# Order of key scoring and position scoring in the tensor engine's per-slot loop

A Trainium2 kernel in raw Bass, reviewed for correctness before it was run.

## The reference

~~~python
import numpy as np
import jax
import jax.numpy as jnp
def _softmax(x, axis=-1):
    return jax.nn.softmax(x, axis=axis)
def _gelu(x):
    return jax.nn.gelu(x, approximate=True)
def _silu(x):
    return jax.nn.silu(x)
def _sigmoid(x):
    return jax.nn.sigmoid(x)
def _layernorm(x, axis=-1, eps=1e-05):
    m = jnp.mean(x, axis=axis, keepdims=True)
    v = jnp.var(x, axis=axis, keepdims=True)
    return (x - m) / jnp.sqrt(v + eps)
def _scatter_add(tgt, idx, src, axis=0):
    return tgt.at[idx].add(src)
def _segment_sum(src, seg, n):
    return jax.ops.segment_sum(src, seg, n)
kernel_name = 'mk_early_fusion_embed_d1_tok_img512_r4_3cd7f2'
def setup_inputs(seed: int=0):
    np.random.seed(seed)
    _w = jnp.asarray
    def _rec_inputs():
        import jax
        import jax.numpy as jnp
        _rk = jax.random.key(seed)
        x = -0.000356955 + 1 * jax.random.normal(jax.random.fold_in(_rk, 1), (8, 3, 224, 224), jnp.float32)
        x_txt = jax.random.randint(jax.random.fold_in(_rk, 51), (8, 512), 0, 12564, jnp.int32)
        return (x, x_txt)
    x, x_txt = _rec_inputs()
    def _L0_tok_setup():
        import jax, jax.numpy as jnp
        import numpy as np
        key = jax.random.key(seed)
        k1, k2, k3 = jax.random.split(key, 3)
        B, C, H, W = (128, 3, 224, 224)
        E, p = (128, 16)
        K = C * p * p
        img = jax.random.normal(k1, (B, C, H, W), dtype=jnp.float32)
        w = jax.random.normal(k2, (E, K), dtype=jnp.float32) * (1.0 / np.sqrt(K))
        b = jax.random.normal(k3, (E,), dtype=jnp.float32)
        return {'img': img, 'w': w, 'b': b, 'patch_size': p}
    _L0_tok_all = _L0_tok_setup()
    _L0_tok_in = {k: v for k, v in _L0_tok_all.items() if k in ('w', 'b')}
    del _L0_tok_all
    def _L0_txt_setup():
        import jax, jax.numpy as jnp
        import numpy as np
        VOCAB = 50257
        D_MODEL = 128
        B, S = (4, 1024)
        key = jax.random.key(seed)
        k_ids, k_w = jax.random.split(key)
        token_ids = jax.random.randint(k_ids, (B, S), 0, VOCAB, dtype=jnp.int64 if jax.config.jax_enable_x64 else jnp.int32)
        w = jax.random.truncated_normal(k_w, -3.0, 3.0, (VOCAB, D_MODEL), dtype=jnp.float32)
        return {'token_ids': token_ids, 'w': w}
    _L0_txt_all = _L0_txt_setup()
    _L0_txt_in = {k: v for k, v in _L0_txt_all.items() if k in ('w',)}
    del _L0_txt_all
    def _L0_attn_setup():
        import jax, jax.numpy as jnp
        import numpy as np
        DIM = 128
        HEADS = 8
        HEAD_DIM = DIM // HEADS
        def sinusoidal_pe(length, d_model):
            pos = jnp.arange(length, dtype=jnp.float32)[:, None]
            div = jnp.exp(jnp.arange(0, d_model, 2, dtype=jnp.float32) * (-jnp.log(jnp.float32(10000.0)) / d_model))
            ang = pos * div
            return jnp.stack([jnp.sin(ang), jnp.cos(ang)], axis=-1).reshape(length, d_model)
        def relative_shift(pos_score):
            B, H, N, M = pos_score.shape
            padded = jnp.pad(pos_score, ((0, 0), (0, 0), (0, 0), (1, 0)))
            padded = padded.reshape(B, H, M + 1, N)
            return padded[:, :, 1:].reshape(B, H, N, M)
        key = jax.random.key(seed)
        ks = jax.random.split(key, 7)
        B, N = (8, 256)
        s = lambda fan: 1.0 / np.sqrt(fan)
        x = jax.random.normal(ks[0], (B, N, DIM), dtype=jnp.float32)
        Wqkv = jax.random.normal(ks[1], (DIM, 3 * DIM), dtype=jnp.float32) * s(DIM)
        Wpos = jax.random.normal(ks[2], (DIM, DIM), dtype=jnp.float32) * s(DIM)
        xav = np.sqrt(6.0 / (HEADS + HEAD_DIM))
        u_bias = jax.random.uniform(ks[3], (HEADS, HEAD_DIM), dtype=jnp.float32, minval=-xav, maxval=xav)
        v_bias = jax.random.uniform(ks[4], (HEADS, HEAD_DIM), dtype=jnp.float32, minval=-xav, maxval=xav)
        Wproj = jax.random.normal(ks[5], (DIM, DIM), dtype=jnp.float32) * s(DIM)
        bproj = jax.random.normal(ks[6], (DIM,), dtype=jnp.float32) * 0.01
        return {'x': x, 'Wqkv': Wqkv, 'Wpos': Wpos, 'u_bias': u_bias, 'v_bias': v_bias, 'Wproj': Wproj, 'bproj': bproj}
    _L0_attn_all = _L0_attn_setup()
    _L0_attn_in = {k: v for k, v in _L0_attn_all.items() if k in ('Wqkv', 'Wpos', 'u_bias', 'v_bias', 'Wproj', 'bproj')}
    del _L0_attn_all
    def _L0_ffn_setup():
        import jax, jax.numpy as jnp
        import numpy as np
        def _haar_dwt2(x):
            a = x[:, ::2, ::2]
            b = x[:, ::2, 1::2]
            c = x[:, 1::2, ::2]
            d = x[:, 1::2, 1::2]
            ll = (a + b + c + d) * 0.5
            lh = (a + b - c - d) * 0.5
            hl = (a - b + c - d) * 0.5
            hh = (a - b - c + d) * 0.5
            return (ll, lh, hl, hh)
        def _haar_idwt2(ll, lh, hl, hh):
            a = (ll + lh + hl + hh) * 0.5
            b = (ll + lh - hl - hh) * 0.5
            c = (ll - lh + hl - hh) * 0.5
            d = (ll - lh - hl + hh) * 0.5
            B, H2, W2 = ll.shape
            out = jnp.zeros((B, 2 * H2, 2 * W2), ll.dtype)
            out = out.at[:, ::2, ::2].set(a)
            out = out.at[:, ::2, 1::2].set(b)
            out = out.at[:, 1::2, ::2].set(c)
            out = out.at[:, 1::2, 1::2].set(d)
            return out
        def _interp_linear_last(x, m):
            n = x.shape[-1]
            pos = jnp.linspace(0.0, 1.0, m, dtype=x.dtype) * (n - 1)
            i0 = jnp.clip(jnp.floor(pos).astype(jnp.int32), 0, n - 2)
            w = pos - i0.astype(x.dtype)
            return x[..., i0] * (1.0 - w) + x[..., i0 + 1] * w
        key = jax.random.key(seed)
        k0, k1, k2 = jax.random.split(key, 3)
        b, f, c, hidden = (128, 64, 128, 512)
        x = jax.random.normal(k0, (b, f, c), dtype=jnp.float32)
        fc1_w = jax.random.normal(k1, (hidden, c), dtype=jnp.float32) * 0.02
        fc1_b = jnp.zeros((hidden,), dtype=jnp.float32)
        fc2_w = jax.random.normal(k2, (c // 2, hidden), dtype=jnp.float32) * 0.02
        fc2_b = jnp.zeros((c // 2,), dtype=jnp.float32)
        return {'x': x, 'fc1_w': fc1_w, 'fc1_b': fc1_b, 'fc2_w': fc2_w, 'fc2_b': fc2_b}
    _L0_ffn_all = _L0_ffn_setup()
    _L0_ffn_in = {k: v for k, v in _L0_ffn_all.items() if k in ('fc1_w', 'fc1_b', 'fc2_w', 'fc2_b')}
    del _L0_ffn_all
    return {'x': x, 'x_txt': x_txt, 'L0_tok_w': _L0_tok_in['w'], 'L0_tok_b': _L0_tok_in['b'], 'L0_txt_w': _L0_txt_in['w'], 'L0_attn_Wqkv': _L0_attn_in['Wqkv'], 'L0_attn_Wpos': _L0_attn_in['Wpos'], 'L0_attn_u_bias': _L0_attn_in['u_bias'], 'L0_attn_v_bias': _L0_attn_in['v_bias'], 'L0_attn_Wproj': _L0_attn_in['Wproj'], 'L0_attn_bproj': _L0_attn_in['bproj'], 'L0_ffn_fc1_w': _L0_ffn_in['fc1_w'], 'L0_ffn_fc1_b': _L0_ffn_in['fc1_b'], 'L0_ffn_fc2_w': _L0_ffn_in['fc2_w'], 'L0_ffn_fc2_b': _L0_ffn_in['fc2_b']}
def reference(x, x_txt, L0_tok_w, L0_tok_b, L0_txt_w, L0_attn_Wqkv, L0_attn_Wpos, L0_attn_u_bias, L0_attn_v_bias, L0_attn_Wproj, L0_attn_bproj, L0_ffn_fc1_w, L0_ffn_fc1_b, L0_ffn_fc2_w, L0_ffn_fc2_b):
    import jax
    import jax.numpy as jnp
    def _L0_tok_ref(img, w, b, patch_size):
        import jax, jax.numpy as jnp
        import numpy as np
        B, C, H, W = img.shape
        p = patch_size
        Hp, Wp = (H // p, W // p)
        S = Hp * Wp
        patches = img.reshape(B, C, Hp, p, Wp, p)
        patches = patches.transpose(0, 2, 4, 1, 3, 5).reshape(B, S, C * p * p)
        out = jnp.einsum('bsk,ek->bse', patches, w) + b
        return out
    def _L0_txt_ref(token_ids, w):
        import jax, jax.numpy as jnp
        import numpy as np
        VOCAB = 50257
        D_MODEL = 128
        B, S = (4, 1024)
        return jnp.take(w, token_ids, axis=0)
    def _L0_attn_ref(x, Wqkv, Wpos, u_bias, v_bias, Wproj, bproj):
        import jax, jax.numpy as jnp
        import numpy as np
        DIM = 128
        HEADS = 8
        HEAD_DIM = DIM // HEADS
        def sinusoidal_pe(length, d_model):
            pos = jnp.arange(length, dtype=jnp.float32)[:, None]
            div = jnp.exp(jnp.arange(0, d_model, 2, dtype=jnp.float32) * (-jnp.log(jnp.float32(10000.0)) / d_model))
            ang = pos * div
            return jnp.stack([jnp.sin(ang), jnp.cos(ang)], axis=-1).reshape(length, d_model)
        def relative_shift(pos_score):
            B, H, N, M = pos_score.shape
            padded = jnp.pad(pos_score, ((0, 0), (0, 0), (0, 0), (1, 0)))
            padded = padded.reshape(B, H, M + 1, N)
            return padded[:, :, 1:].reshape(B, H, N, M)
        B, N, C = x.shape
        scale = HEAD_DIM ** (-0.5)
        qkv = (x @ Wqkv).reshape(B, N, 3, HEADS, HEAD_DIM)
        q = qkv[:, :, 0].transpose(0, 2, 1, 3)
        k = qkv[:, :, 1].transpose(0, 2, 1, 3)
        v = qkv[:, :, 2].transpose(0, 2, 1, 3)
        pe = sinusoidal_pe(N, C)
        p = (pe @ Wpos).reshape(N, HEADS, HEAD_DIM)
        content = jnp.einsum('bhnd,bhmd->bhnm', q + u_bias[None, :, None, :], k)
        pos_score = jnp.einsum('bhnd,mhd->bhnm', q + v_bias[None, :, None, :], p)
        pos_score = relative_shift(pos_score)
        attn = jax.nn.softmax((pos_score + content) * scale, axis=-1)
        out = jnp.einsum('bhnm,bhmd->bhnd', attn, v).transpose(0, 2, 1, 3).reshape(B, N, C)
        return out @ Wproj + bproj
    def _L0_ffn_ref(x, fc1_w, fc1_b, fc2_w, fc2_b):
        import jax, jax.numpy as jnp
        import numpy as np
        def _haar_dwt2(x):
            a = x[:, ::2, ::2]
            b = x[:, ::2, 1::2]
            c = x[:, 1::2, ::2]
            d = x[:, 1::2, 1::2]
            ll = (a + b + c + d) * 0.5
            lh = (a + b - c - d) * 0.5
            hl = (a - b + c - d) * 0.5
            hh = (a - b - c + d) * 0.5
            return (ll, lh, hl, hh)
        def _haar_idwt2(ll, lh, hl, hh):
            a = (ll + lh + hl + hh) * 0.5
            b = (ll + lh - hl - hh) * 0.5
            c = (ll - lh + hl - hh) * 0.5
            d = (ll - lh - hl + hh) * 0.5
            B, H2, W2 = ll.shape
            out = jnp.zeros((B, 2 * H2, 2 * W2), ll.dtype)
            out = out.at[:, ::2, ::2].set(a)
            out = out.at[:, ::2, 1::2].set(b)
            out = out.at[:, 1::2, ::2].set(c)
            out = out.at[:, 1::2, 1::2].set(d)
            return out
        def _interp_linear_last(x, m):
            n = x.shape[-1]
            pos = jnp.linspace(0.0, 1.0, m, dtype=x.dtype) * (n - 1)
            i0 = jnp.clip(jnp.floor(pos).astype(jnp.int32), 0, n - 2)
            w = pos - i0.astype(x.dtype)
            return x[..., i0] * (1.0 - w) + x[..., i0 + 1] * w
        b, f, c = x.shape
        ll, lh, hl, hh = _haar_dwt2(x)
        ll_up = _interp_linear_last(ll, c)
        h = jax.nn.gelu(jnp.einsum('bfc,hc->bfh', ll_up, fc1_w) + fc1_b, approximate=False)
        ll_new = jnp.einsum('bfh,oh->bfo', h, fc2_w) + fc2_b
        return _haar_idwt2(ll_new, lh, hl, hh)
    h = _L0_tok_ref(x, L0_tok_w, L0_tok_b, 16)
    h = jnp.concatenate([h, _L0_txt_ref(x_txt, L0_txt_w)], axis=1)
    h = h + _L0_attn_ref(_layernorm(h, axis=-1), L0_attn_Wqkv, L0_attn_Wpos, L0_attn_u_bias, L0_attn_v_bias, L0_attn_Wproj, L0_attn_bproj)
    h = h + _L0_ffn_ref(_layernorm(h, axis=-1), L0_ffn_fc1_w, L0_ffn_fc1_b, L0_ffn_fc2_w, L0_ffn_fc2_b)
    return h
_drawn_inputs = setup_inputs
def setup_inputs(seed=0):
    import zlib
    import numpy as np
    out = dict(_drawn_inputs(seed))
    spreads = {'L0_ffn_fc1_b': (0.0, 0.8), 'L0_ffn_fc2_b': (0.0, 0.284)}
    factors = {'L0_attn_v_bias': 3.536,
     'L0_attn_bproj': 6.121,
     'L0_ffn_fc1_w': 4.712,
     'L0_ffn_fc2_w': 3.995}
    for name, (base, spread) in spreads.items():
        noise = np.random.default_rng([zlib.crc32(name.encode()), seed]).standard_normal(out[name].shape)
        drawn = base * np.exp(spread * noise) if base else spread * noise
        out[name] = jnp.asarray(drawn.astype(out[name].dtype))
    for name, factor in factors.items():
        out[name] = (out[name] * factor).astype(out[name].dtype)
    return out
~~~

## The kernel before

This version passed the check below.

Parts that the change does not touch are left out, as marked.

~~~python
from contextlib import ExitStack
import concourse.bass as bass
from concourse import mybir
F32 = mybir.dt.float32
BF16 = mybir.dt.bfloat16
I32 = mybir.dt.int32
ALU = mybir.AluOpType
ACT = mybir.ActivationFunctionType
AXIS_X = mybir.AxisListType.X
BATCH = 8
CH = 128
HEADS = 8
DH = CH // HEADS
IMG = 196
TXT = 512
SEQ = IMG + TXT
TILES = 6
TP = SEQ // TILES
HALF = SEQ // 2
KP = 6
HID = 512
LOW = CH // 2
EPS = 1e-5
SCALE = DH**-0.5
GROUP = 4
ROWS = 120
STEPS = 6
SLOTS = 6
Q_PARTS = (0, 0, 0, 1, 1, 2)
K_PARTS = (0, 1, 2, 0, 1, 0)
PACKED = SLOTS * DH
EXTRA = 3
VW = 32
UNITS = HEADS // GROUP
# ... lines 35 to 55 left out
SIDE = {"emb": 1, "emb_turn": 2, "norm_turn": 2, "proj": 4, "v": 2, "heads": 3, "back": 2, "out": 2,
        "low": 1, "fc1": 4, "fc2": 1}
HALF_TILES = TILES // 2
CHUNKS = HID // 128
LOWS = TILES // 2
SPLITS = (0, 1)
SPLIT_Q, SPLIT_K = SPLITS
SLOTS_U = STEPS * GROUP
SLOTS_B = UNITS * SLOTS_U
HALF_Q = STEPS // 2 * ROWS
STEPS_B = UNITS * STEPS
THIRD = 2 * GROUP
THIRDS_U = SLOTS_U // THIRD
THIRDS_B = UNITS * THIRDS_U
LEAD = 20
LAG = 2
PV_FROM = 2
COLS = 2 * ROWS
PAIR = 2
RAW_RING = 4
PAIRS_B = SLOTS_B // PAIR
SHIFT_RING = 3
EARLY_EMB, EARLY_TURN, EARLY_SQUARE = 4, 6, 14
FIN_STEPS = 8
PRESETS = RAW_RING + 2 * UNITS
AT_PROJ = (4, 5, 27, 29)
AT_HEADS = (9, 10, 11)
AT_BACK = (13, 14)
AT_OUT = (16, 17)
AT_LOW = 26
AT_FC1 = (28, 30, 32, 33)
AT_EMB = (34, 35)
AT_EMB_TURN = (36, 37)
AT_FC2 = (38, 39, 40, 41, 42, 43)
AT_V = (44, 45)
AT_NORM_TURN = (46, 47)
AT_FIRST = (6, 29)
AT_REST = (7, 30)
AT_SECOND = (8, 31)
AT_LAST = (9, 32)
AT_FIN_MEAN, AT_FIN_SQUARE, AT_FIN_VAR, AT_FIN_LOW = 18, 20, 22, 25
AT_GELU = 34
AT_MEAN, AT_SQUARE, AT_VAR = 38, 40, 42
# ... lines 99 to 103 left out
def layer(nc, io, out):
    dram = {name: nc.dram_tensor("scratch_" + name, shape, dt, kind="Internal").ap() for name, shape, dt in (
        ("raw", (UNITS, GROUP, SEQ * (SEQ + 1)), F32),
    )}
    with ExitStack() as ctx:
        def sb(name, shape, dt=F32):
            return ctx.enter_context(nc.sbuf_tensor("s_" + name, shape, dt))
        def psum(name, shape, dt=F32):
            return ctx.enter_context(nc.psum_tensor(name, shape, dt))
        def sem(name):
            return ctx.enter_context(nc.semaphore(name))
# ... lines 115 to 387 left out
            center(1)
            normalize(1)
            pool.wait_ge(finish_consts_in, 16 * 7)
            def batch(b):
                before, next_, after = exists(b - 1), exists(b + 1), exists(b + 2)
                if before:
                    add_bias(b - 1)
                move_h(b)
                if next_:
                    keep_h(b + 1)
                if after:
                    gather(b + 2)
                spread_v(b, 1)
                if before:
                    fin_center(b - 1)
                    fin_normalize(b - 1)
                if after:
                    center(b + 2)
                    normalize(b + 2)
                if before:
                    store_result(b - 1)
                if next_:
                    spread_v(b + 1, 0)
            batch(0)
            with pool.Fori(1, BATCH - 2) as b:
                batch(b)
            batch(BATCH - 2)
            batch(BATCH - 1)
            add_bias(BATCH - 1)
            fin_center(BATCH - 1)
            fin_normalize(BATCH - 1)
            store_result(BATCH - 1)
        @block.tensor
        def _(pe):
            side = {"emptied": None}
            def fill(job, b, i=0, bank=None):
                if bank is not None:
                    return bank
                if side["emptied"] is not None:
                    pe.wait_ge(*side["emptied"])
                side["emptied"] = (emptied[job], reached(job, b, i))
                return ps_side[:]
            def embed(b, half):
                if half == 0:
                    fill("emb", b)
                    pe.wait_ge(patches_in, count(b, 16, 16))
                for c in range(half * KP // 2, (half + 1) * KP // 2):
                    last = pe.matmul(ps_side[:, 0:IMG], tok_w[:, c, :], patches[:, c, :],
                                     start=(c == 0), stop=(c == KP - 1))
                if half == 1:
                    last.then_inc(filled["emb"], 1)
            def turn_embedding(b, a):
                fill("emb_turn", b, a)
                pe.wait_ge(emptied["emb"], reached("emb", b))
                alone(pe)
                for i in range(3):
                    j = 3 * a + i
                    n = (IMG - j + TILES - 1) // TILES
                    last = pe.transpose(three(CH)[0:n, i, :], emb_t[:, j:IMG:TILES], ident[:])
                last.then_inc(filled["emb_turn"], 1)
            def turn_normed(b, a):
                fill("norm_turn", b, a)
                pe.wait_ge(normed_ok, count(b, 1, 1))
                for i in range(3):
                    last = pe.transpose(three(TP)[:, i, :], normed[:, 3 * a + i, :], ident[0:TP, 0:TP])
                last.then_inc(filled["norm_turn"], 1)
            def project(b, i):
                fill("proj", b, i)
                pe.wait_ge(emptied["norm_turn"], reached("norm_turn", b, 1))
                m, a = i // 2, i % 2
                pe.matmul(ps_side[:, 0:HALF], w_qkv[:, m * CH:(m + 1) * CH],
                          normed_t[:, a * HALF:(a + 1) * HALF], start=True, stop=True).then_inc(filled["proj"], 1)
            def project_v(b, a):
                fill("v", b, a)
                pe.wait_ge(emptied["norm_turn"], reached("norm_turn", b, 1))
                for i in range(3):
                    last = pe.matmul(three(CH)[0:TP, i, :], normed_t[:, 3 * a + i:SEQ:TILES],
                                     w_qkv[:, 2 * CH:3 * CH], start=True, stop=True)
                last.then_inc(filled["v"], 1)
            def turn_heads(b, c, bank=None):
                bank = fill("heads", b, c, bank)
                pe.wait_ge(out_read, count(b, THIRDS_B, THIRDS_B))
                for i in range(2):
                    for g in range(UNITS):
                        at = (i * UNITS + g) * 128
                        last = pe.transpose(bank[0:TP, at:at + 128], out_t[g][:, 2 * c + i:SEQ:TILES], ident[:])
                last.then_inc(filled["heads"], 1)
            def turn_back(b, a, bank=None):
                bank = fill("back", b, a, bank)
                pe.wait_ge(emptied["heads"], reached("heads", b, 2))
                for i in range(3):
                    last = pe.transpose(three(TP, bank)[:, i, :], heads[:, 3 * a + i, :], ident[0:TP, 0:TP])
                last.then_inc(filled["back"], 1)
            def project_out(b, a, bank=None):
                bank = fill("out", b, a, bank)
                pe.wait_ge(emptied["back"], reached("back", b, 1))
                for i in range(3):
                    last = pe.matmul(three(CH, bank)[0:TP, i, :], heads_n[:, 3 * a + i, :], w_proj[:],
                                     start=True, stop=True)
                last.then_inc(filled["out"], 1)
            def turn_low(b, bank=None):
                bank = fill("low", b, 0, bank)
                pe.wait_ge(low_ok, count(b, 1, 1))
                alone(pe)
                for s in range(LOWS):
                    last = pe.transpose(bank[0:LOW, s * TP:(s + 1) * TP], low[:, s, :], ident[0:TP, 0:TP])
                last.then_inc(filled["low"], 1)
            def widen(b, c, bank=None):
                bank = fill("fc1", b, c, bank)
                pe.wait_ge(emptied["low"], reached("low", b))
                pe.matmul(bank[:, 0:LOWS * TP], w_up[:, c * 128:(c + 1) * 128], low_t[:],
                          start=True, stop=True).then_inc(filled["fc1"], 1)
            def narrow(b, i):
                s, half = i // 2, i % 2
                if i == 0:
                    fill("fc2", b)
                    pe.wait_ge(activated, count(b, 1, 1))
                for c in range(half * CHUNKS // 2, (half + 1) * CHUNKS // 2):
                    last = pe.matmul(ps_side[0:TP, s * LOW:(s + 1) * LOW], hidden[:, c, s * TP:(s + 1) * TP],
                                     fc2_t[:, c, :], start=(c == 0), stop=(c == CHUNKS - 1))
                if i == 2 * LOWS - 1:
                    last.then_inc(filled["fc2"], 1)
            def score_positions(b, n, bank=ps_pos, before=0):
                g, t, hh = n // SLOTS_U % UNITS, n // GROUP % STEPS, n % GROUP
                if t in (0, STEPS // 2) and hh == 0:
                    pe.wait_ge(q_in[g][t // (STEPS // 2)], count(b, 16 * SLOTS, 16 * SLOTS * (n // SLOTS_B + 1)))
                if (used := count(b, SLOTS_B, n - before)) is not None:
                    pe.wait_ge(pos_read, used)
                rows = rows_of(t)
                for a in range(2):
                    last = pe.matmul(bank[0:rows, a, 0:HALF], q_pack[g][:, hh, t * ROWS:t * ROWS + rows],
                                     pos_pack[:, g * GROUP + hh, a * HALF:(a + 1) * HALF], start=True, stop=True)
                last.then_inc(pos_scored, 1)
            def score_keys(b, n):
                g, t, hh = n // SLOTS_U, n // GROUP % STEPS, n % GROUP
                if t == 0 and hh == 0:
                    pe.wait_ge(k_in[g], count(b, 16 * SLOTS, 16 * SLOTS))
                if (used := count(b, SLOTS_B, n)) is not None:
                    pe.wait_ge(summed, used)
                rows = rows_of(t)
                for a in range(2):
                    last = pe.matmul(ps_key[0:rows, a, 0:HALF], q_pack[g][0:PACKED, hh, t * ROWS:t * ROWS + rows],
                                     k_pack[g][:, hh, a * HALF:(a + 1) * HALF], start=True, stop=True)
                last.then_inc(key_scored, 1)
            def turn(b, n):
                t, hh = n // GROUP % STEPS, n % GROUP
                rows = rows_of(t)
                pe.wait_ge(lowered, count(b, SLOTS_B, n + 1))
                if (used := count(b, SLOTS_B, n)) is not None:
                    pe.wait_ge(expd, used)
                for j in range(TILES):
                    last = pe.transpose(tiles3(ps_turn, ROWS)[0:TP, j // 3, j % 3, 0:rows],
                                        shifted[n // GROUP % SHIFT_RING][0:rows, hh, j:SEQ:TILES],
                                        ident[0:rows, 0:rows])
                last.then_inc(turned, 1)
            def weigh(b, m, j):
                u = m // THIRDS_U
                cols_ = rows_of(m * 2 % STEPS) + rows_of(m * 2 % STEPS + 1)
                if j == 0:
                    pe.wait_ge(expd, count(b, SLOTS_B, THIRD * (m + 1)))
                    if (used := count(b, THIRDS_B, m)) is not None:
                        pe.wait_ge(out_read, used)
                    pe.wait_ge(v_spread, count(b, UNITS, u + 1))
                for hh in range(GROUP):
                    last = pe.matmul(ps_out[hh * VW:(hh + 1) * VW, 0:cols_], v_ones[u % UNITS][:, j, hh, :],
                                     probs_t[m % 2][0:TP, hh, j, 0:cols_], start=(j == 0), stop=(j == TILES - 1))
                if j == TILES - 1:
                    last.then_inc(weighed, 1)
            def tail(b, n):
                if exists(b, n - LAG, SLOTS_B):
                    turn(b, n - LAG)
                j = n % THIRD - PV_FROM
                if 0 <= j < TILES and exists(b, n - THIRD, SLOTS_B):
                    weigh(b, n // THIRD - 1, j)
            def side_jobs(b, n):
                before, next_, after = exists(b - 1), exists(b + 1), exists(b + 2)
                if next_ and n in AT_PROJ:
                    project(b + 1, AT_PROJ.index(n))
                if before and n in AT_HEADS:
                    turn_heads(b - 1, AT_HEADS.index(n))
                if before and n in AT_BACK:
                    turn_back(b - 1, AT_BACK.index(n))
                if before and n in AT_OUT:
                    project_out(b - 1, AT_OUT.index(n))
                if after and n in AT_EMB:
                    embed(b + 2, AT_EMB.index(n))
                if after and n in AT_EMB_TURN:
                    turn_embedding(b + 2, AT_EMB_TURN.index(n))
                if before and n == AT_LOW:
                    turn_low(b - 1)
                if before and n in AT_FC1:
                    widen(b - 1, AT_FC1.index(n))
                if before and n in AT_FC2:
                    narrow(b - 1, AT_FC2.index(n))
                if next_ and n in AT_V:
                    project_v(b + 1, AT_V.index(n))
                if after and n in AT_NORM_TURN:
                    turn_normed(b + 2, AT_NORM_TURN.index(n))
            def batch(b):
                for n in range(SLOTS_B):
                    if exists(b, n + LEAD, SLOTS_B):
                        score_positions(b, n + LEAD)
                    score_keys(b, n)
                    tail(b, n)
                    side_jobs(b, n)
            pe.wait_ge(consts_in, 16 * 3)
            for half in range(2):
                embed(0, half)
            pe.wait_ge(more_consts_in, 16 * 5)
            for a in range(2):
                last = pe.matmul(ps_pos[:, a, 0:HALF], w_pos, pe_t[:, a * HALF:(a + 1) * HALF],
                                 start=True, stop=True)
            last.then_inc(pos_projected, 1)
            for a in range(2):
                turn_embedding(0, a)
            pe.wait_ge(no_bias, 1)
            pe.wait_ge(first_part, 1)
            for a in range(2):
                last = pe.matmul(ps_turn[0:HEADS, a, 0:HALF], v_less_u, rest[:, a * HALF:(a + 1) * HALF],
                                 start=True, stop=True)
            last.then_inc(bias_made, 1)
            pe.wait_ge(finish_consts_in, 16 * 7)
            pe.matmul(ps_key[0:LOW, 0, :], interp_t, fc1_t, start=True, stop=True).then_inc(up_done, 1)
            for a in range(2):
                turn_normed(0, a)
            for i in range(4):
                project(0, i)
            for a in range(2):
                project_v(0, a)
            pe.wait_ge(pos_in, 16 * (UNITS * SLOTS + EXTRA))
            pe.wait_ge(presets, PRESETS)
            pe.wait_ge(up_ok, 1)
            for n in range(LEAD):
                score_positions(0, n, (ps_pos, ps_key)[n % 2], before=1)
                if n in (EARLY_EMB, EARLY_EMB + 1):
                    embed(1, n - EARLY_EMB)
                if n in (EARLY_TURN, EARLY_TURN + 1):
                    turn_embedding(1, n - EARLY_TURN)
                if n >= LEAD - 2:
                    turn_normed(1, n - LEAD + 2)
            batch(0)
            with pe.Fori(1, BATCH - 2) as b:
                side["emptied"] = (emptied["norm_turn"], reached("norm_turn", b + 1, 1))
                batch(b)
            side["emptied"] = (emptied["norm_turn"], reached("norm_turn", BATCH - 1, 1))
            batch(BATCH - 2)
            batch(BATCH - 1)
            last_b = BATCH - 1
            for n in range(SLOTS_B, SLOTS_B + THIRD):
                tail(last_b, n)
            pe.wait_ge(summed, BATCH * SLOTS_B)
            for c in range(3):
                turn_heads(last_b, c, free[c])
            for a in range(2):
                turn_back(last_b, a, free[(3, 0)[a]])
            for a in range(2):
                project_out(last_b, a, free[1 + a])
            turn_low(last_b, free[3])
            for c in range(CHUNKS):
                widen(last_b, c, free[c])
            for c in range(CHUNKS):
                pe.wait_ge(activated, last_b + c + 1)
                for s in range(LOWS):
                    last = pe.matmul(free_fc2[s][0:TP, 0:LOW], hidden[:, c, s * TP:(s + 1) * TP],
                                     fc2_t[:, c, :], start=(c == 0), stop=(c == CHUNKS - 1))
            last.then_inc(filled["fc2"], 1)
        @block.scalar
        def _(act):
            def bias_embedding(b):
                act.wait_ge(filled["emb"], reached("emb", b))
                if (used := reached("emb_turn", b - 1, 1)) is not None:
                    act.wait_ge(filled["emb_turn"], used)
                act.activation(emb_t[:], ps_side[:, 0:IMG], ACT.Identity,
                               bias=cols[:, 0:1]).then_inc(emptied["emb"], 1)
            def square(b):
                act.wait_ge(centered_ok, count(b, 1, 1))
                act.activation(squares, normed, ACT.Square).then_inc(squared, 1)
            def take_normed(b, a):
                act.wait_ge(filled["norm_turn"], reached("norm_turn", b, a))
                if (used := count(b, 4, 0)) is not None:
                    act.wait_ge(filled["proj"], used)
                if (used := count(b, 2, 0)) is not None:
                    act.wait_ge(filled["v"], used)
                act.activation(normed_t[:].rearrange("c (p a b) -> c a b p", a=2, b=3)[:, a], three(TP),
                               ACT.Copy).then_inc(emptied["norm_turn"], 1)
            def take_projection(b, i):
                act.wait_ge(filled["proj"], reached("proj", b, i))
                if i == 0:
                    act.wait_ge(filled["norm_turn"], reached("norm_turn", b, 1))
                if i == 2:
                    if (used := count(b, 1, -1)) is not None:
                        act.wait_ge(fin_normed, used)
                m, a = i // 2, i % 2
                act.activation((q_x, k_x)[m][:, a * HALF:(a + 1) * HALF], ps_side[:, 0:HALF],
                               ACT.Copy).then_inc(emptied["proj"], 1)
            def first(b, t):
                if (used := count(b, 16 * SLOTS, 0)) is not None:
                    for packed in (q_in[0] + q_in[1], k_in)[t]:
                        act.wait_ge(packed, used)
                elif t == SPLIT_K:
                    act.wait_ge(pos_in, 16 * (UNITS * SLOTS + EXTRA))
                act.wait_ge(emptied["proj"], reached("proj", b, (1, 3)[t]))
                act.activation(parts[t][:, 0, :], (q_x, k_x)[t], ACT.Identity, bias=(cols[:, 1:2], 0.0)[t]
                               ).then_inc(first_part, 1)
            def second(b, t):
                act.wait_ge(rest_ok, count(b, 2, 1 + t + 1))
                act.activation(parts[t][:, 1, :], rest, ACT.Copy).then_inc(second_part, 1)
            def take_v(b, a):
                act.wait_ge(filled["v"], reached("v", b, a))
                if (used := count(b, UNITS, 0)) is not None:
                    act.wait_ge(v_spread, used)
                act.activation(v_rows[:, 3 * a:3 * a + 3, :], three(CH)[0:TP], ACT.Copy
                               ).then_inc(emptied["v"], 1)
            def take_back(b, a, bank=None):
                act.wait_ge(filled["back"], reached("back", b, a))
                act.activation(heads_n[:, 3 * a:3 * a + 3, :], three(TP, bank), ACT.Copy
                               ).then_inc(emptied["back"], 1)
            def fin_square(b):
                act.wait_ge(fin_centered, count(b, 1, 1))
                if exists(b + 2):
                    act.wait_ge(rest_ok, count(b, 2, 1 + 5))
                act.activation(normed, heads, ACT.Square).then_inc(fin_squared, 1)
            def take_low(b, bank=ps_side):
                act.wait_ge(filled["low"], reached("low", b))
                act.activation(low_t[:], bank[0:LOW, 0:LOWS * TP], ACT.Copy).then_inc(emptied["low"], 1)
            def gelu(b):
                act.wait_ge(emptied["fc1"], reached("fc1", b, 3))
                act.activation(hidden[:], hidden[:], ACT.Gelu).then_inc(activated, 1)
            def read_positions(b, n, bank=ps_pos):
                w, t, hh = n // PAIR, n // GROUP % STEPS, n % PAIR
                if hh == 0:
                    if (used := count(b, 16 * PAIRS_B // RAW_RING, 16 * (w // RAW_RING))) is not None:
                        act.wait_ge(raw_stored[w % RAW_RING], used)
                act.wait_ge(pos_scored, count(b, SLOTS_B, n + 1))
                rows = rows_of(t)
                act.activation(raw[w % RAW_RING][0:rows, hh, 1:SEQ + 1].rearrange("p (a n) -> p a n", a=2),
                               bank[0:rows, :, 0:HALF], ACT.Copy).then_inc(pos_read, 1)
            def store_raw(b, w):
                g, t, half = w // (2 * STEPS) % UNITS, w // 2 % STEPS, w % 2
                rows = dram["raw"][g].rearrange("h (n w) -> n h w", w=SEQ + 1)[t * ROWS:t * ROWS + rows_of(t)]
                act.wait_ge(pos_read, count(b, SLOTS_B, PAIR * (w + 1)))
                alone(act)
                act.dma_start(rows[:, PAIR * half:PAIR * (half + 1)], raw[w % RAW_RING][0:rows_of(t)]
                              ).then_inc(raw_stored[w % RAW_RING], 16)
            def exponentials(b, n):
                m, t, hh = n // THIRD, n // GROUP % STEPS, n % GROUP
                rows = rows_of(t)
                act.wait_ge(turned, count(b, SLOTS_B, n + 1))
                if n % THIRD == 0:
                    if (used := count(b, THIRDS_B, m - 1)) is not None:
                        act.wait_ge(weighed, used)
                at = t % 2 * ROWS
                act.activation(probs_t[m % 2][0:TP, hh, :, at:at + rows].rearrange("p (a b) n -> p a b n", a=2),
                               tiles3(ps_turn, ROWS)[0:TP, :, :, 0:rows], ACT.Exp, scale=SCALE).then_inc(expd, 1)
            def read_out(b, m):
                g, k = m // THIRDS_U % UNITS, m * 2 % STEPS
                cols_ = rows_of(k) + rows_of(k + 1)
                act.wait_ge(weighed, count(b, THIRDS_B, m + 1))
                if k == 0:
                    if (used := count(b, 3, 3 * (m // THIRDS_B))) is not None:
                        act.wait_ge(filled["heads"], used)
                act.activation(out_t[g][:, k * ROWS:k * ROWS + cols_], ps_out[:, 0:cols_],
                               ACT.Copy).then_inc(out_read, 1)
            def tail(b, n):
                if exists(b, n - LAG, SLOTS_B):
                    exponentials(b, n - LAG)
                if n % THIRD == 0 and exists(b, n - 2 * THIRD, SLOTS_B):
                    read_out(b, n // THIRD - 2)
            def side_jobs(b, n):
                before, next_, after = exists(b - 1), exists(b + 1), exists(b + 2)
                if next_ and n in AT_PROJ:
                    take_projection(b + 1, AT_PROJ.index(n))
                if next_ and n in AT_FIRST:
                    first(b + 1, AT_FIRST.index(n))
                if next_ and n in AT_SECOND:
                    second(b + 1, AT_SECOND.index(n))
                if before and n in AT_BACK:
                    take_back(b - 1, AT_BACK.index(n))
                if next_ and n in AT_V:
                    take_v(b + 1, AT_V.index(n))
                if after and n == AT_EMB[-1]:
                    bias_embedding(b + 2)
                if before and n == AT_FIN_SQUARE:
                    fin_square(b - 1)
                if before and n == AT_LOW:
                    take_low(b - 1)
                if after and n == AT_SQUARE:
                    square(b + 2)
                if before and n == AT_GELU:
                    gelu(b - 1)
                if after and n in AT_NORM_TURN:
                    take_normed(b + 2, AT_NORM_TURN.index(n))
            def batch(b):
                for n in range(SLOTS_B):
                    if exists(b, n + LEAD, SLOTS_B):
                        read_positions(b, n + LEAD)
                    tail(b, n)
                    if n % PAIR == PAIR - 1 and exists(b, n + LEAD, SLOTS_B):
                        store_raw(b, (n + LEAD) // PAIR)
                    side_jobs(b, n)
            act.wait_ge(consts_in, 16 * 3)
            bias_embedding(0)
            act.wait_ge(pos_projected, 1)
# ... lines 791 to 1053 left out
def kernel(**inputs):
# ... lines 1055 to 1088 left out
    io = {name: nc.dram_tensor(name, a.shape, mybir.dt.from_np(a.dtype), kind="ExternalInput").ap()
          for name, a in arrays.items()}
    out = nc.dram_tensor("out", (BATCH, SEQ, CH), F32, kind="ExternalOutput").ap()
# ... lines 1092 to 1094 left out
~~~

## The change

The change moves `score_keys(b, n)` to the front of each slot of the tensor engine's batch loop, ahead of `score_positions(b, n + LEAD)`. The key score for slot n is the one the vector engine needs next, while the position score is for a slot twenty places ahead. Issuing the urgent product first should shorten the chain from key score to sum, transpose and exponential. The two products go to different PSUM tensors, and each keeps its own waits.

~~~diff
--- before.py
+++ after.py
@@ -584,11 +584,11 @@
                 if after and n in AT_NORM_TURN:
                     turn_normed(b + 2, AT_NORM_TURN.index(n))
             def batch(b):
                 for n in range(SLOTS_B):
+                    score_keys(b, n)
                     if exists(b, n + LEAD, SLOTS_B):
                         score_positions(b, n + LEAD)
-                    score_keys(b, n)
                     tail(b, n)
                     side_jobs(b, n)
             pe.wait_ge(consts_in, 16 * 3)
             for half in range(2):
~~~

## The check

The check is the build for the chip, then a run in the instruction-level simulator with its race detector on. The run must end, and the outputs must be finite and agree with the reference within bounds. The ways it can end:

A. it passes
B. a data race: two accesses to the same memory (SBUF, PSUM or DRAM) that nothing orders, a PSUM bank conflict among them
C. a semaphore race: a wait that different increments can meet, or an increment or clear that is not ordered with a wait and can change what the wait sees
D. deadlock or hang: instructions wait on each other for ever, whether the build finds the cycle, the simulator stops, or the run times out
E. NaN or inf turns up in an output or on the way
F. wrong values: finite, but they differ from the reference by more than the check allows
G. a read of memory that was never written or still holds another tile's data, or an access out of bounds
H. the build refuses the kernel: no space, an operand or instruction that the hardware rules do not allow, or a check of the builder such as low-precision accumulation
I. the chip stops the program with an error

## The review, before the run

The diff only reorders two calls on the in-order tensor queue. What matters is which waits used to come before each write and no longer do.

**`ps_pos`, steady state.** It is written by `score_positions` and read by ACT's `read_positions`. The writer waits `pos_read` at `count(b, SLOTS_B, n - before)` with `before=0`, so every earlier slot has been read. This wait moves with the call and is safe.

**`ps_key`, steady state.** It is written by `score_keys` and read by the summing step. The writer waits `summed` at `count(b, SLOTS_B, n)`. For every slot after the first, this covers the previous key score, including across the `Fori` trips and batch boundaries. Safe.

**`ps_key`, handover from the prologue.** This place deserves the least trust. The prologue uses `ps_key` as a second position buffer: `score_positions(0, n, (ps_pos, ps_key)[n % 2], before=1)` for n = 0..19. Slot 18 lands in `ps_pos` and slot 19 in `ps_key`. With `before=1`, slot 19 waits only for `pos_read >= 18`, and nothing in the prologue waits for 20.

- Old order: batch 0 began with `score_positions(0, 20)`, whose wait is `pos_read >= 20`. That proved slot 19 had been read out of `ps_key` before `score_keys(0, 0)` wrote there.
- New order: `score_keys(0, 0)` comes first. Its waits are `k_in[0] >= 96` and `summed` at count 0, which asks for nothing. Neither mentions `pos_read`. Its two matmuls write `ps_key[0:120, a, 0:354]` for both `a`, exactly the region ACT reads for slot 19.

Other edges might order the two:

- `turn_normed(1, 1)` runs after slot 19 on PE. Its `fill` waits for `emptied["norm_turn"]` of `take_normed(1, 0)`. If ACT's prologue mirrors PE's, that follows the read of slot 18 and precedes the read of slot 19. It would help only if the omitted ACT prologue placed it after slot 19.
- `k_in[0]` comes from packing batch 0's keys, which depends on the `parts` split and `pos_in`. It does not naturally depend on the slot 19 read.
- `up_ok` is awaited before the early loop, so it is too early.
- The first wait that does prove it, `pos_read >= 20`, now comes after the write.

The timing is also unfavourable. The slot 19 read covers 708 columns per partition, over half a microsecond at ScalarE's rate. PE has only three short transposes between slot 19 and the key matmuls. The Trainium skill's PSUM page says a TensorE write and a ScalarE access in the same bank and quadrant collide without arbitration. If undetected, slot 19's raw scores could be replaced by key scores.

**Deadlock.** `score_positions(b, n + 20)` now also sits behind `summed >= n`. Summing slot n-1 needs shifted rows from its own step and the next, so positions only up to about slot n+7. Positions through n+19 were issued in earlier trips, so no cycle appears.

**`q_pack` and `k_pack`.** The keys of a slot are still scored after its positions, twenty trips later. Key completion still implies position completion for the same slot. `q_in` and `k_in` thresholds are unchanged.

**Counts.** There is one `pos_scored` and one `key_scored` increment per slot, as before. The last 20 slots of the last batch skip positions through `exists`, as before.

**Side bank.** Neither moved call touches `side["emptied"]`, so the `fill` chain is the same.

**Shapes, dtypes, start flags and numerics.** All are unchanged. Each score is a single `start=True, stop=True` matmul per bank.

The open point is whether omitted prologue code supplies an edge from ACT's slot 19 read to PE. The visible code supplies none.

Chances: A 6%, B 87%, C 1%, D 2%, E 0.5%, F 2%, G 0.5%, H 0.5%, I 0.5%.

Forecast: B

## The result

The version failed with a data race.

~~~text
PsumBankConflict: PSUM bank conflict (core 0): PE WRITE(ps_key) and the earlier Activation READ(ps_key) both use PSUM bank 2, partitions 0-31, and nothing orders them: the earlier instruction is Activation instruction #52 and engine PE is only synchronized with Activation instructions through #51. Two engines may not access one 2048-byte PSUM bank within the same 32-partition quadrant at the same time, reads included and whether or not their bytes overlap (here partitions 0-119 on Activation and 0-119 on PE): the bank is one single-ported RAM per partition and the hardware does not arbitrate. On trn2 the NEFF runs to completion and NRT reports TRAINIUM_NC_ERROR_TYPE_PSUM_COLLISION (NRT_EXEC_COMPLETED_WITH_ERR, code 1004), a colliding read can return corrupted data and a colliding Activation or DVE write is mostly dropped; measured for every pairing of a PE write, an Activation read or write and a DVE read or write in one block, clean across quadrants and across banks. Order the two with a semaphore wait, or put them on different banks. (neuron-cc's scheduler fences such pairs, in a pass concourse does not run; Tile serializes the accesses to each PSUM bank.)
Prior Instruction I-5432 : ACT Activation wait:S[pos_scored]>=20 out=[dt.float32@s_raw1_set+710:[[1418, 120], [1, 708]]] in=[dt.float32@ps_key_set:[[1024, 120], [512, 2], [1, 354]], 0, 1, 0] func=ActivationFunctionType.Copy  update:S[pos_read]++1
Current Instruction I-1383 :  PE Matmult wait:S[k_in0]>=96 out=[dt.float32@ps_key_set:[[1024, 120], [1, 354]]] in=[dt.bfloat16@s_k_pack0_set:[[2832, 96], [1, 354]], dt.bfloat16@s_q_pack0_set:[[2832, 96], [1, 120]]] start_tensor_calc=True stop_tensor_calc=True tile_size=(128, 128) tile_position=(0, 0) 
~~~

## The repair

A later version passed the same check. Against the failing version:

~~~diff
--- before.py
+++ after.py
@@ -619,18 +619,19 @@
             pe.wait_ge(up_ok, 1)
             for n in range(LEAD):
                 score_positions(0, n, (ps_pos, ps_key)[n % 2], before=1)
                 if n in (EARLY_EMB, EARLY_EMB + 1):
                     embed(1, n - EARLY_EMB)
                 if n in (EARLY_TURN, EARLY_TURN + 1):
                     turn_embedding(1, n - EARLY_TURN)
                 if n >= LEAD - 2:
                     turn_normed(1, n - LEAD + 2)
+            pe.wait_ge(pos_read, LEAD)
             batch(0)
             with pe.Fori(1, BATCH - 2) as b:
                 side["emptied"] = (emptied["norm_turn"], reached("norm_turn", b + 1, 1))
                 batch(b)
             side["emptied"] = (emptied["norm_turn"], reached("norm_turn", BATCH - 1, 1))
             batch(BATCH - 2)
             batch(BATCH - 1)
             last_b = BATCH - 1
             for n in range(SLOTS_B, SLOTS_B + THIRD):
~~~

## Why

**The fault.** `ps_key` has two jobs that matter here. In the prologue it is the second position bank, through `score_positions(0, n, (ps_pos, ps_key)[n % 2], before=1)`. In the batch loop it holds the key scores. With `LEAD = 20`, the last prologue slot is 19, and 19 is odd, so it is written to `ps_key` and must be read out by ACT before the first key score lands there.

**What PE has waited for.** `before=1` makes the wait for slot 19 `pos_read >= 18`. Each read adds one, so this proves slots 0 to 17 read. Slots 1 to 17 of the odd series are thus out of `ps_key`. The read of slot 19 is the twentieth increment, and nothing in PE's prologue waits for 20.

**What the order used to supply.** In trip n = 0 of `batch(0)`, the earlier version called `score_positions(0, 20)` first. With `before=0` its wait is for 20 reads. That wait was meant for `ps_pos`, but on the in-order PE queue it also stood in front of `score_keys(0, 0)`.

After the change `score_keys(0, 0)` comes first. It waits `k_in[g]` at 16 * 6 = 96 and `summed` at nothing already used, so its matmul can start while ACT is still reading slot 19.

**The message agrees field by field.**
- The prior instruction waits `S[pos_scored]>=20`, so it is the read of slot 19. Its output is `s_raw1` at +710. Slot 19 gives w = 9, 9 % 4 = 1, hh = 1, and 709 + 1 = 710.
- Its input is `ps_key`, and its update is `S[pos_read]++1`, the increment PE had not yet waited for.
- The current instruction waits `S[k_in0]>=96` and writes 354 columns of `ps_key` on 120 partitions. That is the a = 0 half of `score_keys(0, 0)`.
- PE was synchronized with ACT through #51, and the read is #52.

**The repair.** Its one line, `pe.wait_ge(pos_read, LEAD)` before `batch(0)`, makes PE wait for all 20 prologue reads before any key score. This is a real cure. It adds the missing order between the read and the write, at the same count the old order gave by way of slot 20. The new order inside the loop is kept.

Once is enough. Inside `batch`, `score_positions(b, n + LEAD)` uses the default bank `ps_pos`, so in the batches PE writes only key scores to `ps_key`, guarded by `summed`. After the last batch, `pe.wait_ge(summed, BATCH * SLOTS_B)` stands before the `free` banks, whose definition is left out. The diff holds no other line.

The repaired version passed with the key score first, so that order neither deadlocks nor has a further race that the check can find.

**Not settled.** The message does not say which ACT instruction is #51 or which wait covered it. The a = 1 matmul has the same exposure, but the message names only the a = 0 one. No run shows wrong values from this version, or whether the new order is any faster.

## On a chip

The fault can do harm on a chip: by the Trainium skill's PSUM page, a TensorE write against a ScalarE read in one bank and quadrant at the same time is not arbitrated, the run ends with a collision error, and the colliding read mostly returns wrong data. By the code, even without an exact overlap the matmul could overwrite slot 19's position scores before ACT copies them. No chip run is shown, so whether the two actually meet in time is open.

## The review in hindsight

The review forecast the right letter and named the right pair of instructions. The deciding step was to ask which waits had stood before the first key score's write to `ps_key` and no longer did. It counted that "slot 19 waits only for `pos_read >= 18`" and that the old `score_positions(0, 20)` carried the missing `pos_read >= 20`.

It then tested the other possible edges (`turn_normed(1, 1)`, `k_in[0]`, `up_ok`) and found none in the visible code that covers the read. It rightly left open that omitted prologue code might add one, and the run showed that none does. Its deadlock argument leaned on summing code that is left out, but the repaired version keeps the same order and passed. There is no real flaw to name.

## What to carry to other kernels

When two calls on one in-order queue are swapped, list the waits that the first one carried and check every later instruction that leaned on them, including for buffers the wait was not written for. Pay special attention to the handover from a prologue that borrows a buffer to the loop that owns it: count the prologue's last reads against the last wait before the loop's first write. If only a neighbour's wait covers that handover, put an explicit wait there. In PSUM this must order reads as well as writes, by bank and 32-partition quadrant.
